# A change to a kernel

A Trainium2 kernel in raw Bass. Each change is traced through the code before it is run; then its result is given, and at the end why.

## The inputs

From the reference program:

~~~python
kernel_name = 'mk_xattn_ffn_d1_seqx_r4_23f5b4'
~~~

The reference program's inputs, by name, type and shape:

~~~text
x: float32 [4, 512, 512]
itok_BxS_13_99985: int32 [4, 512]
ctx_2048: float32 [4, 512, 512]
L0_ffn_w_gate: float32 [2048, 512]
L0_ffn_w_up: float32 [2048, 512]
L0_ffn_w_down: float32 [512, 2048]
L0_ffn_ln_weight: float32 [2048]
~~~

## The kernel

This version passes the check below. Parts that the changes do not touch are left out, as marked.

~~~python
from contextlib import ExitStack
import concourse.bass as bass
from concourse import mybir
ALU = mybir.AluOpType
ACT = mybir.ActivationFunctionType
AXX = mybir.AxisListType.X
F32 = mybir.dt.float32
F16 = mybir.dt.float16
BF16 = mybir.dt.bfloat16
I16 = mybir.dt.int16
I32 = mybir.dt.int32
ABSMAX = bass.bass_isa.ReduceOp.absmax
SUM = bass.bass_isa.ReduceOp.add
P = 128
LN_EPS = 1e-5
RMS_EPS = 1e-6
QUANT_EPS = 1e-5
QMAX = 127.0
# ... lines 19 to 30 left out
):
    T, D = x.shape
    E = experts.shape[0]
    F = w_gate.shape[0]
    KC = D // P
    NT = T // P
    NX = E - 1
    NS = NX + NT
    CPP = T // P
    NC = F // D
# ... lines 41 to 43 left out
    WCH = 2048
    WN = D * F // P // WCH
    assert (T, D, E, F) == (2048, 512, 4, 2048) and experts.shape[1] == D and WN == 4
    ctx = ExitStack()
    with ctx:
# ... lines 49 to 52 left out
        X1 = sb("X1", [P, NT * D], F32)
# ... lines 54 to 77 left out
        wsum = sb("wsum", [P, 3 * WN], F32)
        wtot = sb("wtot", [P, 3 * WN], F32)
        wmean = sb("wmean", [P, 3], F32)
        wscale = sb("wscale", [P, 3], F32)
# ... lines 82 to 133 left out
        lnw = S1[:, 0:F]
        h = S1[:, F:2 * F]
        xi = S1[:, 2 * F:2 * F + D // 2].bitcast(I16)
        xc = S1[:, 2 * F + D:2 * F + 2 * D]
        x_rest = S1[:, 2 * F + 2 * D:].bitcast(BF16)
        qx = [x_rest[:, i * D:(i + 1) * D] for i in range(2)]
        qxT = [x_rest[:, (2 + i) * D:(3 + i) * D].rearrange("p (k t) -> p k t", k=KC) for i in range(2)]
        S0 = STAGE[:, 0:WN * WCH]
        hw = [S0[:, i * F:(i + 1) * F] for i in range(2)]
        qi = S0[:, 2 * F:2 * F + F // 2].bitcast(I16)
        qh = S0[:, 3 * F:4 * F].bitcast(BF16)[:, 0:F]
# ... lines 145 to 147 left out
        res = [CTf[:, F + i * D:F + (i + 1) * D] for i in range(2)]
        junk = CTf[:, F + 2 * D:F + 3 * D].bitcast(BF16)
        g_b = [g_a[:, :], h_a[:, :]]
        oidx = sb("oidx", [P, 2], I32)
        stb = sb("stb", [P, 2, 6], F32)
        mvb = sb("mvb", [P, 2, 2], F32)
        sx = sb("sx", [P, 2, 10], F32)
        sh = sb("sh", [P, 2, 13], F32)
# ... lines 156 to 159 left out
        d_ps, gate_ps, up_ps = bank[0:2], bank[4:6], bank[6:8]
# ... lines 161 to 165 left out
        x_in = [sem(f"x_in{s}") for s in range(NS)]
        w_in = [sem(f"w_in{c}") for c in range(3 * WN)]
        lnw_in = sem("lnw_in")
# ... lines 169 to 198 left out
        y_ok = sem("y_ok")
        added = sem("added")
        merged = sem("merged")
        w_abs = sem("w_abs")
        w_tot = sem("w_tot")
        w_mean = sem("w_mean")
        w_int = sem("w_int")
        w_q = sem("w_q")
        wT_ok = [sem(f"wT_ok{i}") for i in range(2)]
        b_bn = sem("b_bn")
        b_mv = sem("b_mv")
        b_ve = sem("b_ve")
        b_r = sem("b_r")
        b_neg = sem("b_neg")
        b_xc = sem("b_xc")
        b_max = sem("b_max")
        b_inv = sem("b_inv")
        b_f = sem("b_f")
        b_a = sem("b_a")
        b_gu = sem("b_gu")
        b_xi = sem("b_xi")
        b_q = sem("b_q")
        b_qT = [sem(f"b_qT{i}") for i in range(2)]
        gate_ok = sem("gate_ok")
        gu_ok = sem("gu_ok")
        gs_ok = sem("gs_ok")
        hb_ok = sem("hb_ok")
        sq_ok = sem("sq_ok")
        hw_ok = sem("hw_ok")
        hm_ok = sem("hm_ok")
        p_v = sem("p_v")
        p_r = sem("p_r")
        p_rk = sem("p_rk")
        v_m = sem("v_m")
        v_i = sem("v_i")
        v_f = sem("v_f")
        p_a = sem("p_a")
        p_d = sem("p_d")
        qi_ok = sem("qi_ok")
        q_ok = sem("q_ok")
        qT_ok = [sem(f"qT_ok{i}") for i in range(2)]
        d_ok = sem("d_ok")
        res_ok = sem("res_ok")
        oidx_ok = sem("oidx_ok")
        out_ok = [sem(f"out_ok{i}") for i in range(2)]
        stood_apart = sem("stood_apart")
        block = ctx.enter_context(nc.Block())
        def w_chunk(c):
            a = (c % (2 * WN)) * WCH
            return STAGE[:, a:a + WCH]
        def w_dram(c):
            w, j = divmod(c, WN)
# ... lines 251 to 253 left out
        def load(eng, c, parts=range(4)):
            for i in parts:
                if c < 2 * WN:
                    part = slice(i * WCH // D // 4, (i + 1) * WCH // D // 4)
                    to = w_chunk(c).rearrange("p (c h) -> p c h", h=D)[:, part, :]
                    eng.dma_start(to, w_dram(c)[:, part, :]).then_inc(w_in[c], 16)
                else:
                    part = slice(i * WCH // 4, (i + 1) * WCH // 4)
                    eng.dma_start(w_chunk(c)[:, part], w_dram(c)[:, part]).then_inc(w_in[c], 16)
# ... lines 263 to 269 stand in the diff
            return not isinstance(u, int) or 0 <= u < NT
        def past(u, n):
            return not isinstance(u, int) or u >= n
        def col(t, c, n=1):
            return t[:, c:c + n]
        def apart(eng, u):
            if not isinstance(u, int):
                eng.sem_inc(stood_apart, 1)
        @block.sync
        def _(sp):
            sp.dma_start(tok, token_ids.rearrange("(p c) -> p c", p=P)).then_inc(tok_in, 16)
# ... lines 281 to 283 left out
            def slot_xT(s):
                sp.wait_ge(xh_ok, s + 1)
                sp.wait_ge(xl_ok, s + 1)
                if s >= 2:
                    sp.wait_ge(z_ok, s - 1)
                sp.dma_start_transpose(out=xT[s % 2][:, :, :], in_=xhl[s % 2][:, :]).then_inc(xT_ok[s % 2], 16)
            def slot_hT(s):
                sp.wait_ge(hh_ok, s + 1)
                sp.wait_ge(hl_ok, s + 1)
                if s >= 2:
                    sp.wait_ge(y_ok, s - 1)
                sp.dma_start_transpose(out=hT[s % 2][:, :, :], in_=hhl[s % 2][:, :]).then_inc(hT_ok[s % 2], 16)
            def weights_T(c):
                sp.wait_ge(w_q, c + 1)
                if c == 3 * WN - 2:
                    sp.wait_ge(merged, NX)
# ... lines 300 to 302 left out
            def tile_qxT(u, par):
                sp.wait_ge(b_q, u + 1)
                apart(sp, u)
                if past(u, 2):
                    sp.wait_ge(gu_ok, NC * (u - 1))
                    apart(sp, u)
                sp.dma_start_transpose(out=qxT[par], in_=qx[par]).then_inc(b_qT[par], 16)
            def tile_qT(u, par):
                sp.wait_ge(q_ok, u + 1)
                apart(sp, u)
                if past(u, 2):
                    sp.wait_ge(d_ok, u - 1)
                    apart(sp, u)
                else:
                    sp.wait_ge(y_ok, NS)
                sp.dma_start_transpose(out=qT[par], in_=qh).then_inc(qT_ok[par], 16)
            sp.wait_ge(x_in[2], 16)
            load(sp, 0)
            slot_xT(0)
            load(sp, 1)
            slot_xT(1)
            for t in range(NS + 1):
                if t + 2 < NS:
# ... lines 326 to 335 stand in the diff
                if live(u - 1):
                    tile_qT(u - 1, 1 - par)
            for u in range(2):
                step(u, u % 2)
            with sp.Fori(2, NT - 3, 2) as u:
                step(u, 0)
                step(u + 1, 1)
            for u in range(NT - 2, NT + 1):
                step(u, u % 2)
            for i in range(2):
                sp.wait_ge(out_ok[i], 16 * NT // 2)
        @block.gpsimd
        def _(pool):
# ... lines 349 to 361 left out
            def gather(s):
                nc.gpsimd.indirect_dma_start(x_rows(s), None, x,
                                             bass.IndirectOffsetOnAxis(ap=idx[:, s:s + 1], axis=0)
                                             ).then_inc(x_in[s], 16)
            def slot_r(s):
                pool.wait_ge(ln_ve, s + 1)
                if s >= 4:
                    pool.wait_ge(xn_ok, s - 3)
                nc.gpsimd.tensor_tensor(col(rx, s % 4), col(ve, s % 4), half_neg[:, :], ALU.pow).then_inc(ln_r, 1)
            def slot_xl(s):
                pool.wait_ge(xh_ok, s + 1)
                nc.gpsimd.tensor_tensor(xhl[s % 2][:, D:], xn[:, :], xhl[s % 2][:, 0:D], ALU.subtract).then_inc(xl_ok, 1)
            pool.wait_ge(idx_ok, 1)
            gather(0)
            gather(1)
            gather(2)
            pool.wait_ge(nsq_ok, E)
            nc.gpsimd.partition_all_reduce(nsq[:, 4:8], nsq[:, 0:4], P, ABSMAX).then_inc(nmax_ok, 1)
            gather(3)
            gather(4)
            slot_r(0)
            gather(5)
            slot_xl(0)
            slot_r(1)
# ... lines 386 to 410 stand in the diff
                pool.wait_ge(b_r, 2 * u + 1)
                apart(pool, u)
                nc.gpsimd.tensor_scalar(sx[:, par, 2:3], sx[:, par, 1:2], QMAX / QUANT_EPS, 0.0,
                                        ALU.mult, ALU.add).then_inc(b_r, 1)
            def x_steps(u, par):
                pool.wait_ge(b_max, u + 1)
                if past(u, 2):
                    pool.wait_ge(hb_ok, NC * (u - 1))
                apart(pool, u)
                nc.gpsimd.tensor_scalar(sx[:, par, 3:4], sx[:, par, 4:5], sx[:, par, 1:2], QUANT_EPS,
                                        ALU.mult, ALU.max).then_inc(b_a, 1)
                pool.wait_ge(b_a, u + 1)
                apart(pool, u)
                nc.gpsimd.tensor_scalar(sx[:, par, 6:8], wq127[:, 0:2], sx[:, par, 3:4], None,
                                        ALU.mult).then_inc(b_gu, 1)
            def weigh(u, par, c):
                pool.wait_ge(hb_ok, NC * u + c + 1)
                if past(u, 2):
                    pool.wait_ge(qi_ok, u - 1)
                nc.gpsimd.tensor_tensor(hw[par][:, c * D:(c + 1) * D], h[:, c * D:(c + 1) * D],
                                        lnw[:, c * D:(c + 1) * D], ALU.mult).then_inc(hw_ok, 1)
            def h_scalars(u, par):
                s = sh[:, par, :]
                pool.wait_ge(sq_ok, 2 * (u + 1))
                apart(pool, u)
                nc.gpsimd.tensor_scalar(s[:, 2:3], s[:, 0:1], s[:, 1:2], F * RMS_EPS, ALU.add, ALU.add).then_inc(p_v, 1)
                pool.wait_ge(p_v, u + 1)
# ... lines 438 to 440 left out
                nc.gpsimd.tensor_scalar(s[:, 4:5], s[:, 3:4], float(F) ** 0.5 * QMAX / QUANT_EPS, 0.0,
                                        ALU.mult, ALU.add).then_inc(p_rk, 1)
            def h_steps(u, par):
                s = sh[:, par, :]
                pool.wait_ge(v_m, u + 1)
                apart(pool, u)
                nc.gpsimd.tensor_scalar(s[:, 9:10], s[:, 7:8], s[:, 3:4], float(F) ** 0.5, ALU.mult, ALU.mult).then_inc(p_a, 1)
                pool.wait_ge(p_a, 2 * u + 1)
                apart(pool, u)
                nc.gpsimd.tensor_scalar(s[:, 10:11], s[:, 9:10], QUANT_EPS, 0.0, ALU.max, ALU.add).then_inc(p_a, 1)
                pool.wait_ge(p_a, 2 * u + 2)
                if past(u, 2):
                    pool.wait_ge(res_ok, u - 1)
                apart(pool, u)
                nc.gpsimd.tensor_scalar(s[:, 11:12], s[:, 10:11], wq127[:, 2:3], None, ALU.mult).then_inc(p_d, 1)
            def scatter(u, par):
                if past(u, 2):
                    pool.wait_ge(out_ok[par], (u - par) * 8)
                nc.gpsimd.tensor_copy(oidx[:, par:par + 1], idx[:, bass.ds(u + NX, 1)]).then_inc(oidx_ok, 1)
                pool.wait_ge(oidx_ok, u + 1)
                pool.wait_ge(res_ok, u + 1)
# ... lines 462 to 470 stand in the diff
                    h_scalars(u - 1, 1 - par)
                if live(u):
                    weigh(u, par, 0)
                    weigh(u, par, 1)
                if live(u - 1):
                    h_steps(u - 1, 1 - par)
                if live(u):
                    weigh(u, par, 2)
                if live(u + 2):
                    x_scalars(u + 2, par)
                if live(u + 1):
                    x_steps(u + 1, 1 - par)
                if live(u):
                    weigh(u, par, 3)
                if live(u - 3):
                    scatter(u - 3, 1 - par)
# ... lines 487 to 494 left out
        def _(act):
            for n, e in enumerate(EXPERT_ORDER):
# ... lines 497 to 499 left out
                nc.scalar.activation(CTf[:, 0:KC * D], S1[:, e * KC * D:(e + 1) * KC * D], ACT.Square,
                                     accum_out=col(nsq, e)).then_inc(nsq_ok, 1)
            act.wait_ge(scale_ok, 1)
            act.wait_ge(nsq_ok, E)
            def slot_xh(s):
# ... lines 505 to 507 left out
                nc.scalar.activation(xhl[s % 2][:, 0:D], xn[:, :], ACT.Copy).then_inc(xh_ok, 1)
            for g in range(E * KC):
                e, k = EXPERT_ORDER[g // KC], g % KC
                act.wait_ge(ct_ps_ok, g + 1)
                a = e * CE + k * D
                nc.scalar.activation(CT[:, a:a + D], ct_ps[g % NB], ACT.Copy, scale=C_SCALE).then_inc(ct_hi, 1)
                if g in (4, 5):
                    slot_xh(g - 4)
            def load_part(t, part):
                if t in LOAD:
# ... lines 518 to 523 stand in the diff
                    slot_xh(t + 2)
                act.wait_ge(z_ok, t + 1)
                if t:
                    act.wait_ge(h_ok, t)
                nc.scalar.activation(g_a[:, :], z_ps[t % 2], ACT.Silu, scale=Z_SCALE).then_inc(g_ok, 1)
                load_part(t, 1)
                act.wait_ge(h_ok, t + 1)
                if t >= 2:
                    act.wait_ge(hT_ok[t % 2], 16 * (t // 2))
                nc.scalar.activation(hhl[t % 2][:, 0:D], h_a[:, :], ACT.Copy).then_inc(hh_ok, 1)
                load_part(t, 2)
                if t in ABS:
                    c = ABS[t]
                    act.wait_ge(w_in[c], 64)
                    if c:
# ... lines 539 to 579 stand in the diff
                if live(u):
                    act.wait_ge(b_gu, u + 1)
                    silu(u, par, 0)
                if live(u + 1):
                    tile_xi(u + 1, 1 - par)
                if live(u):
                    silu(u, par, 1)
                if live(u - 1):
                    tile_qi(u - 1, 1 - par)
                if live(u):
                    silu(u, par, 2)
                if live(u + 2):
                    tile_xc(u + 2, par)
                if live(u):
                    silu(u, par, 3)
                    square(u, par, 0)
# ... lines 596 to 603 left out
        def _(pe):
# ... lines 605 to 643 left out
            def slot_y(s, par):
                off = pe.value_load(off_i[0:1, bass.ds(s, 1)], min_val=0, max_val=(E - 1) * CE)
                pe.wait_ge(hT_ok[par], 8 * (s - par) + 16)
                if past(s, 2):
                    pe.wait_ge(added, s - 1)
                product(y_ps[par], hT[par], off).then_inc(y_ok, 1)
            for t in range(5):
                if t <= 2:
                    pe.wait_ge(ct_lo, (2 * NB - 1, 2 * NB, E * KC)[t])
                slot_z(t, t % 2)
                if t >= 2:
                    slot_y(t - 2, t % 2)
            with pe.Fori(5, NS - 1, 2) as t:
                slot_z(t, 1)
                slot_y(t - 2, 1)
# ... lines 659 to 665 stand in the diff
                for w, ps, done in ((0, gate_ps, gate_ok), (1, up_ps, gu_ok)):
                    if w == 0 and (past(u, 1) or c >= 2):
                        pe.wait_ge(hb_ok, NC * u + c - 1)
                    block_w = WT[:, w * up0 + c * WCH:w * up0 + (c + 1) * WCH].rearrange(
                        "p (c k i) -> p k c i", c=WCH // D, k=KC)
                    for k in range(KC):
                        last = nc.tensor.matmul(ps[c % 2].rearrange("p (c i) -> p c i", i=P), qxT[par][:, k, :],
                                                block_w[:, k, :, :], start=(k == 0), stop=(k == KC - 1))
                    last.then_inc(done, 1)
            def down(u, par, part):
                if part == 0:
                    pe.wait_ge(qT_ok[par], 8 * (u - par) + 16)
                    if past(u, 2):
                        pe.wait_ge(res_ok, u - 1)
# ... lines 680 to 683 left out
                if part == NC - 1:
                    last.then_inc(d_ok, 1)
            def step(u, par):
                if live(u):
                    gate_up(u, par, 0)
                if live(u - 3):
                    down(u - 3, 1 - par, NC - 1)
                for c in range(1, NC):
                    if live(u):
                        gate_up(u, par, c)
                    if live(u - 2):
                        down(u - 2, par, c - 1)
# ... lines 696 to 703 stand in the diff
            for u in range(2, 4):
                step(u, u % 2)
            with pe.Fori(4, NT - 1, 2) as u:
                step(u, 0)
                step(u + 1, 1)
            for u in range(NT, NT + 3):
                step(u, u % 2)
        @block.vector
        def _(dve):
# ... lines 713 to 735 left out
            src, dst, step = scan[0], scan[1], 1
            while step < CPP:
                link(nc.vector.tensor_tensor(dst[:, :, PAD:], src[:, :, PAD:],
                                             src[:, :, PAD - step:PAD + CPP - step], ALU.add))
                src, dst, step = dst, src, 2 * step
# ... lines 741 to 743 left out
            nc.vector.tensor_scalar(starts[:, 0:NX], cross[:, 4:4 + NX], -1.0, float(T), ALU.mult, ALU.add).then_inc(chain, 1)
            nc.vector.tensor_tensor(pg, src[:, :, PAD - 1:PAD + CPP - 1], bc(cross[:, 0:NX], CPP), ALU.add).then_inc(chain, 1)
# ... lines 746 to 748 left out
            nc.vector.tensor_tensor(val[:, 1:, :], pg, bc(starts[:, 0:NX], CPP), ALU.add).then_inc(chain, 1)
# ... lines 750 to 767 left out
            nc.vector.tensor_tensor(hi_tok, hi_f, bc(tpos, NT), ALU.mult).then_inc(hot_ok, 1)
# ... lines 769 to 793 left out
            nc.vector.tensor_scalar(RR, bits[:, 0:1].bitcast(F32), 2.0**64, None, ALU.mult).then_inc(chain, 1)
# ... lines 795 to 797 left out
            nc.vector.reciprocal(IR, RR).then_inc(chain, 1)
            nc.vector.reciprocal(IB, BB).then_inc(chain, 1)
            done[0] += 2
            dve.wait_ge(chain, done[0])
            nc.vector.tensor_scalar(C_SCALE, IR, 2.0**14, None, ALU.mult).then_inc(chain, 1)
            nc.vector.tensor_scalar(Z_SCALE, RR, 2.0**-14 / XN_SCALE, None, ALU.mult).then_inc(chain, 1)
            nc.vector.tensor_scalar(H_SCALE, RR, IB, 2.0**-9 / XN_SCALE, ALU.mult, ALU.mult).then_inc(chain, 1)
            done[0] += 3
            dve.wait_ge(chain, done[0])
            nc.vector.tensor_scalar(Y_SCALE, RR, BB, 2.0**-19, ALU.mult, ALU.mult).then_inc(scale_ok, 1)
# ... lines 808 to 811 left out
            nc.vector.tensor_scalar(off_i[:, NX:], s1[0:1, :], float(CE), None, ALU.mult).then_inc(off_ok, 1)
            def group_lo(g):
# ... lines 814 to 816 left out
                nc.vector.scalar_tensor_tensor(CT[:, a + KC * D:a + (KC + 1) * D], ct_ps[g % NB], C_SCALE,
                                               CT[:, a:a + D], ALU.mult, ALU.subtract).then_inc(ct_lo, 1)
            def slot_stats(s):
# ... lines 820 to 822 left out
                nc.vector.bn_stats(st[:, s % 2, :], x_rows(s)).then_inc(ln_bn, 1)
# ... lines 824 to 826 left out
                nc.vector.bn_aggr(mv[:, s % 4, :], st[:, s % 2, :]).then_inc(ln_mv, 1)
# ... lines 828 to 830 left out
                nc.vector.tensor_scalar(col(ve, s % 4), mv[:, s % 4, 1:2], LN_EPS, XN_SCALE**-2,
                                        ALU.add, ALU.mult).then_inc(ln_ve, 1)
            def slot_xn(s):
# ... lines 834 to 837 left out
                nc.vector.tensor_scalar(xn[:, :], x_rows(s), mv[:, s % 4, 0:1], col(rx, s % 4),
                                        ALU.subtract, ALU.mult).then_inc(xn_ok, 1)
            def slot_add(s):
                dve.wait_ge(y_ok, s + 1)
                dve.wait_ge(xn_ok, s + 1)
                if s < NX:
                    nc.vector.tensor_scalar(y_extra[s], y_ps[s % 2], col(mask, s), None, ALU.mult).then_inc(added, 1)
                else:
                    nc.vector.scalar_tensor_tensor(x_rows(s), y_ps[s % 2], col(mask, s), x_rows(s),
                                                   ALU.mult, ALU.add).then_inc(added, 1)
# ... lines 848 to 861 left out
            nc.vector.tensor_scalar(hot[:, 0:NX - 1, :], er[:, 1:, :], -1.0, 1.0, ALU.mult, ALU.add).then_inc(chain, 1)
            nc.vector.tensor_tensor(s2, t1[:, 0, :], t1[:, 1, :], ALU.add).then_inc(chain, 1)
            done[0] += 2
            dve.wait_ge(chain, done[0])
            link(nc.vector.tensor_tensor(s2, s2, t1[:, 2, :], ALU.add))
            nc.vector.tensor_scalar(mask[:, NX:], s2, 0.0, Y_SCALE, ALU.is_equal, ALU.mult).then_inc(mask_ok, 1)
            link(nc.vector.tensor_tensor(t1[:, 0:NX - 1, :], t1[:, 0:NX - 1, :], hot[:, 0:NX - 1, :], ALU.mult))
            link(nc.vector.tensor_reduce(xsum[:, 0:NX], t1, AXX, ALU.add))
            nc.vector.tensor_scalar(mask[:, 0:NX], xsum[:, 0:NX], Y_SCALE, None, ALU.mult).then_inc(mask_ok, 1)
            link(nc.vector.tensor_scalar(gt, gt, -1.0, 1.0, ALU.mult, ALU.add))
# ... lines 872 to 878 stand in the diff
                    slot_stats(t + 3)
                if t < NS:
                    dve.wait_ge(g_ok, t + 1)
                    if t:
                        dve.wait_ge(hh_ok, t)
                        dve.wait_ge(hl_ok, t)
                    nc.vector.scalar_tensor_tensor(h_a[:, :], z_ps[t % 2], H_SCALE, g_a[:, :],
                                                   ALU.mult, ALU.mult).then_inc(h_ok, 1)
                if t >= 3:
                    slot_add(t - 3)
                if t < NS:
                    dve.wait_ge(hh_ok, t + 1)
                    nc.vector.tensor_tensor(hhl[t % 2][:, D:], h_a[:, :], hhl[t % 2][:, 0:D], ALU.subtract).then_inc(hl_ok, 1)
                if t - 1 in QUANT:
                    c = QUANT[t - 1]
                    dve.wait_ge(w_int, c + 1)
                    if c >= 2:
                        dve.wait_ge(wT_ok[c % 2], 16 * (c // 2))
                    nc.vector.tensor_scalar(w_tern[c % 2][:, :], w_chunk(c).bitcast(I32), 1.0, -1.0,
                                            ALU.min, ALU.max).then_inc(w_q, 1)
                if t + 1 in QUANT and QUANT[t + 1] % WN == 0:
                    w = QUANT[t + 1] // WN
                    dve.wait_ge(w_tot, w + 1)
                    link(nc.vector.tensor_reduce(col(wmean, w), wtot[:, w * WN:(w + 1) * WN], AXX, ALU.add))
                    link(nc.vector.tensor_scalar(col(wmean, w), col(wmean, w), 1.0 / (D * F), QUANT_EPS,
# ... lines 904 to 910 stand in the diff
                        if b:
                            dve.wait_ge(merged, b)
                        tau = dve.value_load(tau_i[0:1, b:b + 1], min_val=0, max_val=(NT - 1) * D)
# ... lines 914 to 1011 stand in the diff
                if live(u + 2):
                    tile_stats(u + 2, par)
                if live(u - 1):
                    hidden_max(u - 1, 1 - par, 1)
                if live(u + 2):
                    tile_mean(u + 2, par)
                if live(u - 1):
                    hidden_both(u - 1, 1 - par)
                if live(u + 2):
                    tile_var(u + 2, par)
                if live(u - 1):
                    hidden_inv(u - 1, 1 - par)
# ... lines 1024 to 1029 stand in the diff
                    result(u - 3, 1 - par)
                if live(u):
                    hidden(u, par, 2)
                if live(u + 2):
                    tile_max(u + 2, par)
                if live(u - 1):
                    hidden_q(u - 1, 1 - par)
                if live(u + 2):
                    tile_inv(u + 2, par)
                if live(u):
                    hidden(u, par, 3)
# ... lines 1041 to 1047 stand in the diff
                step(u + 1, 1)
            for u in range(NT - 2, NT + 3):
                step(u, u % 2)
def kernel(x, itok_BxS_13_99985, ctx_2048, L0_ffn_w_gate, L0_ffn_w_up, L0_ffn_w_down, L0_ffn_ln_weight):
    import numpy as np
    import concourse.bacc as bacc
    from concourse.bass_utils import run_bass_kernel_spmd
# ... lines 1055 to 1071 left out
~~~

## The check

Each version is built for the chip and then run in the instruction-level simulator with its race detector on. The run must end, and the outputs must be finite and agree with the reference within bounds. A version can fail by a data race, a semaphore race, a deadlock, NaN or inf, wrong values, a read of memory that it has not written, or a refusal by the build. The simulator fills memory that was never written with NaN and refuses most reads of bytes that still belong to an earlier tile. The race detector takes semaphore waits and drains, with what follows from them, as order. Queue order serves between TensorE's matmuls and transposes, except in the row-tile case below; on another engine it does not order a compute instruction's write after an earlier compute instruction's read, whatever the distance. It also counts as data races, when nothing orders them, two engines on one PSUM bank and 32-partition quadrant, reads included; two matmuls from different row tiles of one tiling mode into one bank and quadrant; and two Pool instructions in which different Q7 cores both read or both write the same 16 partitions, the cores being counted from each operand's start partition. A wait on an engine's compute instruction covers its earlier compute instructions. Most reads of SBUF or PSUM bytes last written under another tensor's name are refused, padding included.

## Change 1, to the kernel above

~~~diff
--- before.py
+++ after.py
@@ -263,7 +263,7 @@
         def x_rows(s):
             return x_extra[s] if s < NX else X1[:, (s - NX) * D:(s - NX + 1) * D]
         ABS = {1 + c: c for c in range(3 * WN)}
-        QUANT = {5 + c if c < 3 * WN - 2 else NS - 3 * WN + c: c for c in range(3 * WN)}
+        QUANT = {5 + c if c < 3 * WN - 2 else NS - 1 - 3 * WN + c: c for c in range(3 * WN)}
         LOAD = {c - 2: c for c in range(2, 2 * WN)} | {c - WN * 2 + 7: c for c in range(2 * WN, 3 * WN)}
         EXPERT_ORDER = [1, 2, 3, 0]
         def live(u):
@@ -326,10 +326,10 @@
                     slot_xT(t + 2)
                 if t < NS:
                     slot_hT(t)
+                if t == NS - 1:
+                    tile_qxT(0, 0)
                 if t - 1 in QUANT:
                     weights_T(QUANT[t - 1])
-            sp.dma_start(lnw, ln_weight.partition_broadcast(P)).then_inc(lnw_in, 16)
-            tile_qxT(0, 0)
             def step(u, par):
                 if live(u + 1):
                     tile_qxT(u + 1, 1 - par)
@@ -386,25 +386,6 @@
             gather(6)
             slot_xl(1)
             slot_r(2)
-            gathered = [7]
-            for t in range(NS + 1):
-                if t + 3 < NS:
-                    slot_r(t + 3)
-                for _ in range(2 if t < 8 else 0):
-                    if gathered[0] < NS:
-                        gather(gathered[0])
-                        gathered[0] += 1
-                if t + 2 < NS:
-                    slot_xl(t + 2)
-                if t in QUANT:
-                    c = QUANT[t]
-                    pool.wait_ge(w_mean, c // WN + 1)
-                    nc.gpsimd.tensor_scalar(w_chunk(c).bitcast(I32), w_chunk(c), col(wscale, c // WN), 0.0,
-                                            ALU.mult, ALU.add).then_inc(w_int, 1)
-                if t + 1 in QUANT and QUANT[t + 1] % WN == 0:
-                    c = QUANT[t + 1]
-                    pool.wait_ge(w_abs, c + WN)
-                    nc.gpsimd.partition_all_reduce(wtot[:, c:c + WN], wsum[:, c:c + WN], P, SUM).then_inc(w_tot, 1)
             def x_scalars(u, par):
                 pool.wait_ge(b_ve, u + 1)
                 nc.gpsimd.tensor_tensor(sx[:, par, 1:2], sx[:, par, 0:1], half_neg[:, :], ALU.pow).then_inc(b_r, 1)
@@ -462,9 +443,29 @@
                 apart(pool, u)
                 nc.gpsimd.indirect_dma_start(out, bass.IndirectOffsetOnAxis(ap=oidx[:, par:par + 1], axis=0),
                                              res[par], None).then_inc(out_ok[par], 16)
-            x_scalars(0, 0)
-            x_steps(0, 0)
-            x_scalars(1, 1)
+            gathered = [7]
+            for t in range(NS + 1):
+                if t + 3 < NS:
+                    slot_r(t + 3)
+                for _ in range(2 if t < 8 else 0):
+                    if gathered[0] < NS:
+                        gather(gathered[0])
+                        gathered[0] += 1
+                if t + 2 < NS:
+                    slot_xl(t + 2)
+                if t in QUANT:
+                    c = QUANT[t]
+                    pool.wait_ge(w_mean, c // WN + 1)
+                    nc.gpsimd.tensor_scalar(w_chunk(c).bitcast(I32), w_chunk(c), col(wscale, c // WN), 0.0,
+                                            ALU.mult, ALU.add).then_inc(w_int, 1)
+                if t + 1 in QUANT and QUANT[t + 1] % WN == 0:
+                    c = QUANT[t + 1]
+                    pool.wait_ge(w_abs, c + WN)
+                    nc.gpsimd.partition_all_reduce(wtot[:, c:c + WN], wsum[:, c:c + WN], P, SUM).then_inc(w_tot, 1)
+                if t == NS - 2:
+                    x_scalars(0, 0)
+                    x_scalars(1, 1)
+                    x_steps(0, 0)
             pool.wait_ge(lnw_in, 16)
             def step(u, par):
                 if live(u - 1):
@@ -518,6 +519,36 @@
                     if part == 0 and LOAD[t] >= 2 * WN:
                         act.wait_ge(w_q, LOAD[t] - 2 * WN + 1)
                     load(act, LOAD[t], (part,))
+            def tile_xc(u, par):
+                act.wait_ge(b_neg, u + 1)
+                if past(u, 1):
+                    act.wait_ge(b_xi, u)
+                nc.scalar.activation(xc, X1[:, bass.ds(u * D, D)], ACT.Identity, bias=sx[:, par, 5:6]).then_inc(b_xc, 1)
+            def tile_xi(u, par):
+                act.wait_ge(b_f, u + 1)
+                if past(u, 1):
+                    act.wait_ge(b_q, u)
+                nc.scalar.activation(xi, xc, ACT.Copy, scale=sx[:, par, 9:10]).then_inc(b_xi, 1)
+            def silu(u, par, c):
+                act.wait_ge(gate_ok, NC * u + c + 1)
+                if past(u, 1) or c >= 2:
+                    act.wait_ge(hb_ok, NC * u + c - 1)
+                nc.scalar.activation(g_b[c % 2], gate_ps[c % 2], ACT.Silu, scale=sx[:, par, 6:7]).then_inc(gs_ok, 1)
+            def square(u, par, half):
+                if isinstance(u, int) and u == 0:
+                    act.wait_ge(y_ok, NS)
+                act.wait_ge(hb_ok, NC * u + 2 * (half + 1))
+                if past(u, 1) or half:
+                    act.wait_ge(sq_ok, 2 * u + half)
+                if past(u, 2):
+                    act.wait_ge(p_v, u - 1)
+                nc.scalar.activation(junk, h[:, half * F // 2:(half + 1) * F // 2], ACT.Square,
+                                     accum_out=sh[:, par, half:half + 1]).then_inc(sq_ok, 1)
+            def tile_qi(u, par):
+                act.wait_ge(v_f, u + 1)
+                if past(u, 1):
+                    act.wait_ge(q_ok, u)
+                nc.scalar.activation(qi, hw[par], ACT.Copy, scale=sh[:, par, 12:13]).then_inc(qi_ok, 1)
             for t in range(NS):
                 load_part(t, 0)
                 if t + 2 < NS:
@@ -539,41 +570,15 @@
                         act.wait_ge(w_abs, c)
                     nc.scalar.activation(w_junk, w_chunk(c), ACT.Abs, accum_out=col(wsum, c)).then_inc(w_abs, 1)
                 load_part(t, 3)
-            def tile_xc(u, par):
-                act.wait_ge(b_neg, u + 1)
-                if past(u, 1):
-                    act.wait_ge(b_xi, u)
-                nc.scalar.activation(xc, X1[:, bass.ds(u * D, D)], ACT.Identity, bias=sx[:, par, 5:6]).then_inc(b_xc, 1)
-            def tile_xi(u, par):
-                act.wait_ge(b_f, u + 1)
-                if past(u, 1):
-                    act.wait_ge(b_q, u)
-                nc.scalar.activation(xi, xc, ACT.Copy, scale=sx[:, par, 9:10]).then_inc(b_xi, 1)
-            def silu(u, par, c):
-                act.wait_ge(gate_ok, NC * u + c + 1)
-                if past(u, 1) or c >= 2:
-                    act.wait_ge(hb_ok, NC * u + c - 1)
-                nc.scalar.activation(g_b[c % 2], gate_ps[c % 2], ACT.Silu, scale=sx[:, par, 6:7]).then_inc(gs_ok, 1)
-            def square(u, par, half):
-                act.wait_ge(hb_ok, NC * u + 2 * (half + 1))
-                if past(u, 1) or half:
-                    act.wait_ge(sq_ok, 2 * u + half)
-                if past(u, 2):
-                    act.wait_ge(p_v, u - 1)
-                nc.scalar.activation(junk, h[:, half * F // 2:(half + 1) * F // 2], ACT.Square,
-                                     accum_out=sh[:, par, half:half + 1]).then_inc(sq_ok, 1)
-            def tile_qi(u, par):
-                act.wait_ge(v_f, u + 1)
-                if past(u, 1):
-                    act.wait_ge(q_ok, u)
-                nc.scalar.activation(qi, hw[par], ACT.Copy, scale=sh[:, par, 12:13]).then_inc(qi_ok, 1)
+                if t == NS - 5:
+                    act.wait_ge(w_q, 2 * WN)
+                    act.dma_start(lnw, ln_weight.partition_broadcast(P)).then_inc(lnw_in, 16)
+                if t == NS - 2:
+                    tile_xc(0, 0)
+                    tile_xi(0, 0)
+                    tile_xc(1, 1)
             act.wait_ge(hl_ok, NS)
             act.wait_ge(hh_ok, NS)
-            tile_xc(0, 0)
-            tile_xi(0, 0)
-            tile_xc(1, 1)
-            act.wait_ge(y_ok, NS)
-            act.wait_ge(w_q, 3 * WN)
             def step(u, par):
                 if live(u - 1):
                     square(u - 1, 1 - par, 1)
@@ -659,7 +664,6 @@
                 slot_z(t + 1, 0)
                 slot_y(t - 1, 0)
             slot_y(NS - 2, 1)
-            slot_y(NS - 1, 0)
             def gate_up(u, par, c):
                 if c == 0:
                     pe.wait_ge(b_qT[par], 8 * (u - par) + 16)
@@ -696,8 +700,12 @@
             for i in range(2):
                 pe.wait_ge(wT_ok[i], 16 * WN)
             pe.wait_ge(w_abs, 3 * WN)
-            for u in range(2):
-                step(u, u)
+            gate_up(0, 0, 0)
+            gate_up(0, 0, 1)
+            slot_y(NS - 1, 0)
+            gate_up(0, 0, 2)
+            gate_up(0, 0, 3)
+            step(1, 1)
             for i in range(2):
                 pe.wait_ge(wT_ok[i], 16 * 3 * WN // 2)
             pe.wait_ge(added, NS)
@@ -872,7 +880,82 @@
             link(nc.vector.tensor_reduce(xsum[:, NX:], gt[:, :, 1:NT], AXX, ALU.add))
             link(nc.vector.tensor_scalar(tau_i[:, :], xsum[0:1, NX:], float(D), None, ALU.mult))
             dve.wait_ge(mask_ok, 2)
-            for t in range(NS + 3):
+            def tile_stats(u, par):
+                if past(u, 2):
+                    dve.wait_ge(b_mv, u - 1)
+                nc.vector.bn_stats(stb[:, par, :], X1[:, bass.ds(u * D, D)]).then_inc(b_bn, 1)
+            def tile_mean(u, par):
+                dve.wait_ge(b_bn, u + 1)
+                if past(u, 2):
+                    dve.wait_ge(b_xc, u - 1)
+                apart(dve, u)
+                nc.vector.bn_aggr(mvb[:, par, :], stb[:, par, :]).then_inc(b_mv, 1)
+            def tile_var(u, par):
+                dve.wait_ge(b_mv, u + 1)
+                if past(u, 2):
+                    dve.wait_ge(b_r, 2 * (u - 1))
+                nc.vector.tensor_scalar(sx[:, par, 5:6], mvb[:, par, 0:1], -1.0, None, ALU.mult).then_inc(b_neg, 1)
+                nc.vector.tensor_scalar(sx[:, par, 0:1], mvb[:, par, 1:2], LN_EPS, None, ALU.add).then_inc(b_ve, 1)
+            def tile_max(u, par):
+                dve.wait_ge(b_xc, u + 1)
+                if past(u, 2):
+                    dve.wait_ge(b_a, u - 1)
+                nc.vector.tensor_reduce(sx[:, par, 4:5], xc, AXX, ALU.max, apply_absolute_value=True).then_inc(b_max, 1)
+            def tile_inv(u, par):
+                dve.wait_ge(b_max, u + 1)
+                nc.vector.reciprocal(sx[:, par, 8:9], sx[:, par, 4:5]).then_inc(b_inv, 1)
+            def tile_factor(u, par):
+                dve.wait_ge(b_inv, u + 1)
+                dve.wait_ge(b_r, 2 * (u + 1))
+                nc.vector.tensor_scalar(sx[:, par, 9:10], sx[:, par, 8:9], QMAX, sx[:, par, 2:3],
+                                        ALU.mult, ALU.min).then_inc(b_f, 1)
+            def tile_qx(u, par):
+                dve.wait_ge(b_xi, u + 1)
+                if past(u, 2):
+                    dve.wait_ge(b_qT[par], 8 * (u - par))
+                nc.vector.tensor_copy(qx[par], xi).then_inc(b_q, 1)
+            def hidden(u, par, c):
+                dve.wait_ge(gs_ok, NC * u + c + 1)
+                dve.wait_ge(gu_ok, NC * u + c + 1)
+                if past(u, 1):
+                    dve.wait_ge(sq_ok, 2 * u - 1 + c // 2)
+                    dve.wait_ge(hw_ok, NC * (u - 1) + c + 1)
+                nc.vector.scalar_tensor_tensor(h[:, c * D:(c + 1) * D], up_ps[c % 2], sx[:, par, 7:8], g_b[c % 2],
+                                               ALU.mult, ALU.mult).then_inc(hb_ok, 1)
+            def hidden_max(u, par, half):
+                dve.wait_ge(hw_ok, NC * u + 2 * (half + 1))
+                if past(u, 2):
+                    dve.wait_ge(v_m, u - 1)
+                nc.vector.tensor_reduce(sh[:, par, 5 + half:6 + half], hw[par][:, half * F // 2:(half + 1) * F // 2],
+                                        AXX, ALU.max, apply_absolute_value=True).then_inc(hm_ok, 1)
+            def hidden_both(u, par):
+                s = sh[:, par, :]
+                dve.wait_ge(hm_ok, 2 * (u + 1))
+                if past(u, 2):
+                    dve.wait_ge(p_a, 2 * (u - 1))
+                nc.vector.tensor_tensor(s[:, 7:8], s[:, 5:6], s[:, 6:7], ALU.max).then_inc(v_m, 1)
+            def hidden_inv(u, par):
+                s = sh[:, par, :]
+                dve.wait_ge(v_m, u + 1)
+                nc.vector.reciprocal(s[:, 8:9], s[:, 7:8]).then_inc(v_i, 1)
+            def hidden_factor(u, par):
+                s = sh[:, par, :]
+                dve.wait_ge(v_i, u + 1)
+                dve.wait_ge(p_rk, u + 1)
+                nc.vector.tensor_scalar(s[:, 12:13], s[:, 8:9], QMAX, s[:, 4:5], ALU.mult, ALU.min).then_inc(v_f, 1)
+            def hidden_q(u, par):
+                dve.wait_ge(qi_ok, u + 1)
+                if past(u, 1):
+                    dve.wait_ge(qT_ok[1 - par], 8 * (u + par))
+                nc.vector.tensor_copy(qh, qi).then_inc(q_ok, 1)
+            def result(u, par):
+                dve.wait_ge(d_ok, u + 1)
+                dve.wait_ge(p_d, u + 1)
+                if past(u, 2):
+                    dve.wait_ge(out_ok[par], 8 * (u - par))
+                nc.vector.scalar_tensor_tensor(res[par], d_ps[par], sh[:, par, 11:12], X1[:, bass.ds(u * D, D)],
+                                               ALU.mult, ALU.add).then_inc(res_ok, 1)
+            for t in range(NS + 2):
                 if t + 2 < NS:
                     slot_xn(t + 2)
                 if t + 3 < NS:
@@ -904,7 +987,7 @@
                                                  ALU.mult, ALU.max))
                     link(nc.vector.tensor_scalar(col(wq127, w), col(wmean, w), 1.0 / QMAX, None, ALU.mult))
                     nc.vector.reciprocal(col(wscale, w), col(wmean, w)).then_inc(w_mean, 1)
-                if t == NS - 2:
+                if t == NS - 3:
                     dve.wait_ge(xn_ok, NS)
                     dve.wait_ge(added, t - 2)
                     for b in range(NX):
@@ -914,98 +997,24 @@
                         tile = X1[:, bass.ds(tau, D)]
                         nc.vector.tensor_tensor(tile, tile, y_extra[b], ALU.add).then_inc(merged, 1)
                     dve.wait_ge(merged, NX)
-            def tile_stats(u, par):
-                if past(u, 2):
-                    dve.wait_ge(b_mv, u - 1)
-                nc.vector.bn_stats(stb[:, par, :], X1[:, bass.ds(u * D, D)]).then_inc(b_bn, 1)
-            def tile_mean(u, par):
-                dve.wait_ge(b_bn, u + 1)
-                if past(u, 2):
-                    dve.wait_ge(b_xc, u - 1)
-                apart(dve, u)
-                nc.vector.bn_aggr(mvb[:, par, :], stb[:, par, :]).then_inc(b_mv, 1)
-            def tile_var(u, par):
-                dve.wait_ge(b_mv, u + 1)
-                if past(u, 2):
-                    dve.wait_ge(b_r, 2 * (u - 1))
-                nc.vector.tensor_scalar(sx[:, par, 5:6], mvb[:, par, 0:1], -1.0, None, ALU.mult).then_inc(b_neg, 1)
-                nc.vector.tensor_scalar(sx[:, par, 0:1], mvb[:, par, 1:2], LN_EPS, None, ALU.add).then_inc(b_ve, 1)
-            def tile_max(u, par):
-                dve.wait_ge(b_xc, u + 1)
-                if past(u, 2):
-                    dve.wait_ge(b_a, u - 1)
-                nc.vector.tensor_reduce(sx[:, par, 4:5], xc, AXX, ALU.max, apply_absolute_value=True).then_inc(b_max, 1)
-            def tile_inv(u, par):
-                dve.wait_ge(b_max, u + 1)
-                nc.vector.reciprocal(sx[:, par, 8:9], sx[:, par, 4:5]).then_inc(b_inv, 1)
-            def tile_factor(u, par):
-                dve.wait_ge(b_inv, u + 1)
-                dve.wait_ge(b_r, 2 * (u + 1))
-                nc.vector.tensor_scalar(sx[:, par, 9:10], sx[:, par, 8:9], QMAX, sx[:, par, 2:3],
-                                        ALU.mult, ALU.min).then_inc(b_f, 1)
-            def tile_qx(u, par):
-                dve.wait_ge(b_xi, u + 1)
-                if past(u, 2):
-                    dve.wait_ge(b_qT[par], 8 * (u - par))
-                nc.vector.tensor_copy(qx[par], xi).then_inc(b_q, 1)
-            def hidden(u, par, c):
-                dve.wait_ge(gs_ok, NC * u + c + 1)
-                dve.wait_ge(gu_ok, NC * u + c + 1)
-                if past(u, 1):
-                    dve.wait_ge(sq_ok, 2 * u - 1 + c // 2)
-                    dve.wait_ge(hw_ok, NC * (u - 1) + c + 1)
-                nc.vector.scalar_tensor_tensor(h[:, c * D:(c + 1) * D], up_ps[c % 2], sx[:, par, 7:8], g_b[c % 2],
-                                               ALU.mult, ALU.mult).then_inc(hb_ok, 1)
-            def hidden_max(u, par, half):
-                dve.wait_ge(hw_ok, NC * u + 2 * (half + 1))
-                if past(u, 2):
-                    dve.wait_ge(v_m, u - 1)
-                nc.vector.tensor_reduce(sh[:, par, 5 + half:6 + half], hw[par][:, half * F // 2:(half + 1) * F // 2],
-                                        AXX, ALU.max, apply_absolute_value=True).then_inc(hm_ok, 1)
-            def hidden_both(u, par):
-                s = sh[:, par, :]
-                dve.wait_ge(hm_ok, 2 * (u + 1))
-                if past(u, 2):
-                    dve.wait_ge(p_a, 2 * (u - 1))
-                nc.vector.tensor_tensor(s[:, 7:8], s[:, 5:6], s[:, 6:7], ALU.max).then_inc(v_m, 1)
-            def hidden_inv(u, par):
-                s = sh[:, par, :]
-                dve.wait_ge(v_m, u + 1)
-                nc.vector.reciprocal(s[:, 8:9], s[:, 7:8]).then_inc(v_i, 1)
-            def hidden_factor(u, par):
-                s = sh[:, par, :]
-                dve.wait_ge(v_i, u + 1)
-                dve.wait_ge(p_rk, u + 1)
-                nc.vector.tensor_scalar(s[:, 12:13], s[:, 8:9], QMAX, s[:, 4:5], ALU.mult, ALU.min).then_inc(v_f, 1)
-            def hidden_q(u, par):
-                dve.wait_ge(qi_ok, u + 1)
-                if past(u, 1):
-                    dve.wait_ge(qT_ok[1 - par], 8 * (u + par))
-                nc.vector.tensor_copy(qh, qi).then_inc(q_ok, 1)
-            def result(u, par):
-                dve.wait_ge(d_ok, u + 1)
-                dve.wait_ge(p_d, u + 1)
-                if past(u, 2):
-                    dve.wait_ge(out_ok[par], 8 * (u - par))
-                nc.vector.scalar_tensor_tensor(res[par], d_ps[par], sh[:, par, 11:12], X1[:, bass.ds(u * D, D)],
-                                               ALU.mult, ALU.add).then_inc(res_ok, 1)
-            dve.wait_ge(added, NS)
-            dve.wait_ge(w_q, 2 * WN)
-            tile_stats(0, 0)
-            tile_stats(1, 1)
-            tile_mean(0, 0)
-            tile_mean(1, 1)
-            tile_var(0, 0)
-            tile_var(1, 1)
-            tile_max(0, 0)
-            tile_inv(0, 0)
-            tile_factor(0, 0)
-            tile_qx(0, 0)
-            tile_max(1, 1)
-            tile_inv(1, 1)
-            tile_factor(1, 1)
-            dve.wait_ge(w_q, 3 * WN)
-            dve.wait_ge(y_ok, NS)
+                if t == NS - 2:
+                    dve.wait_ge(added, NX + 2)
+                    dve.wait_ge(merged, NX)
+                    dve.wait_ge(w_q, 2 * WN)
+                    tile_stats(0, 0)
+                    tile_stats(1, 1)
+                    tile_mean(0, 0)
+                    tile_mean(1, 1)
+                    tile_var(0, 0)
+                    tile_var(1, 1)
+                    tile_max(0, 0)
+                    tile_inv(0, 0)
+                    tile_factor(0, 0)
+                if t == NS - 1:
+                    tile_qx(0, 0)
+                    tile_max(1, 1)
+                    tile_inv(1, 1)
+                    tile_factor(1, 1)
             def step(u, par):
                 if live(u):
                     hidden(u, par, 0)
@@ -1024,6 +1033,8 @@
                     hidden_factor(u - 1, 1 - par)
                 if live(u):
                     hidden(u, par, 1)
+                if isinstance(u, int) and u == 0:
+                    slot_add(NS - 1)
                 if live(u + 1):
                     tile_qx(u + 1, 1 - par)
                 if live(u - 3):
@@ -1041,7 +1052,11 @@
                     hidden_max(u, par, 0)
                 if live(u + 2):
                     tile_factor(u + 2, par)
-            for u in range(4):
+            dve.wait_ge(added, NS - 1)
+            dve.wait_ge(w_q, 3 * WN)
+            step(0, 0)
+            dve.wait_ge(added, NS)
+            for u in range(1, 4):
                 step(u, u % 2)
             with dve.Fori(4, NT - 3, 2) as u:
                 step(u, 0)
~~~

### Trace

1. Hunks, in order, with NS = 19, NT = 16, NX = 3, WN = 4, NC = 4.
- `QUANT`: chunks 10 and 11 move from t = 17, 18 to t = 16, 17.
- SP: the `lnw` load leaves SP; `tile_qxT(0, 0)` moves to t = 18, before `weights_T(11)`.
- Pool: the main loop moves below the helper definitions; `x_scalars(0)`, `x_scalars(1)`, `x_steps(0)` run at t = 17.
- ACT: helpers move up; `square` gains a `y_ok` wait for u = 0; `lnw` is loaded at t = 14; `tile_xc(0)`, `tile_xi(0)`, `tile_xc(1)` run at t = 17; the waits `y_ok, NS` and `w_q, 3 * WN` go.
- PE: `slot_y(18)` moves between `gate_up(0, 0, 1)` and `gate_up(0, 0, 2)`.
- DVE: loop length 21 instead of 22; merge at t = 16; first tiles prepared at t = 17 and 18; `slot_add(18)` moves into `step(0)`; the waits are regrouped.

2. QUANT counts. Chunks 0..9 sit at 5..14 and 10, 11 at 16, 17, with no duplicate key. Pool scales chunk 10 at t = 16 and 11 at t = 17. DVE quantises at 17 and 18, and SP transposes at 17 and 18. For chunk 11 DVE waits `wT_ok[1]` >= 80, five transposes (1, 3, 5, 7, 9), the last issued by SP at t = 15. For chunk 10, `wT_ok[0]` >= 80 is chunks 0, 2, 4, 6, 8. Both are met. SP at t = 17 also waits `merged, NX`; DVE merges at t = 16. No cycle here.

3. Earlier merge. At t = 16 `slot_xn(18)` is issued first, so `dve.wait_ge(xn_ok, NS)` can reach 19 and covers the earlier statistics reads. `slot_add(13)` precedes the merge, so `added` reaches 14 = t - 2. Could `tau` select a tile whose `slot_add` is still to come? Yes, for slots 14..18, but both operations add into the same tile, and `dve.wait_ge(merged, NX)` separates the merge's write from the later read-modify-write. All normalisation reads of X1 precede it through `xn_ok`. The sum is the same up to rounding.

4. First tiles on DVE, t = 17. `added` >= 5 means slots 0..4, hence X1 tiles 0 and 1; `merged` >= 3 handles extras; `w_q` >= 8 releases chunks 4..7. `tile_max(0)` waits `b_xc` 1. ACT reaches `tile_xc(0)` after its own t = 17 body, which needs `h_ok` 18, issued earlier in this DVE trip. `b_neg` 1 comes from `tile_var(0)`, also earlier. `tile_factor(0)` needs `b_r` 2, from Pool's `x_scalars(0)`. Pool gets there after scaling chunk 11, whose `w_mean` was made at t = 12. Putting `x_scalars(1)` next makes `b_r` 4 in the order the waits expect (2u + 1 = 3 within it), since `tile_var(1)` is issued before `tile_max(0)`. `x_steps(0)` waits `b_max` 1, which does not depend on it. Closed.

5. Aliases in STAGE. `w_chunk(c)` uses (c % 8) * 2048. `lnw`, `h`, `xi`, `xc` and `x_rest` are views of S1; S0 is the first 8192 columns, chunks 0..3 and 8..11. The definition of S1 is left out; the passing code's `w_q, 2 * WN` gate agrees with its holding chunks 4..7. Is any view written before chunk 7 is read for the last time? ACT loads `lnw` after `act.wait_ge(w_q, 2 * WN)`, DVE t = 13, ahead of ACT t = 14 and independent of it. `xc` and `xi` follow the same ACT wait, and `qx` the DVE wait. Pool reads `lnw` only after `lnw_in` 16, the full count that the Trainium skill's DMA page requires.

6. S0 without ACT's `w_q, 3 * WN`. Does something write `hw` or `qi` over chunks 8..11 too early? `weigh(0, ...)` waits `hb_ok`, from `hidden(0, ...)`, after DVE's `dve.wait_ge(w_q, 3 * WN)`. `qi` waits `v_f`, and `qh` waits `qi_ok`, both later in that chain. No early write remains.

7. CTf without ACT's general `y_ok, NS`. `junk` is a CTf view, and the late `slot_y(18)` still reads CT. `square(0, 0, 0)` and `square(0, 0, 1)` both have literal u = 0, so each waits `y_ok` 19; later squares are behind them on ACT with `sq_ok` waits. `qT` is guarded by SP's `sp.wait_ge(y_ok, NS)`, and `res` comes after `d_ok`. `g_b` reuses `g_a` and `h_a`: ACT's waits on `hl_ok` and `hh_ok` 19 remain, and `hl(18)` follows the DVE read of `g_a`. Closed.

8. `xc` and `xi` chain. `tile_xi(0)` needs `b_f` 1, the end of DVE t = 17. `tile_xc(1)` waits `b_xi` 1, after both `tile_max(0)` and `tile_xi(0)` have read `xc`. DVE t = 18 then needs `g_ok` 19, which ACT can give after t = 17. `tile_qx(0)` waits `b_xi` 1; `tile_xi(1)` in ACT's step 0 waits `b_q` 1 before overwriting `xi`.

9. Transposes on SP, t = 18. `slot_hT(18)` needs `hl_ok` 19 and `y_ok` 17. `slot_y(16)` needs `added` 15, given by DVE t = 17. `tile_qxT(0)` needs `b_q` 1, after DVE's chunk 11. Could DVE wait for SP's later `weights_T(11)`? DVE's waits at t = 18 stop at `wT_ok[1]` 80. The transposes share SP, so no second transposing stream appears; `lnw` on ACT is a plain DMA.

10. PE and DVE around slot 18. PE runs `slot_y(17)`, then `gate_up(0, 0, 0)` and `(0, 0, 1)`, which need `b_qT[0]` 16 but no `hb_ok`. `slot_y(18)` needs `hT_ok[0]` 8 * 18 + 16 = 160, ten transposes, and `added` 17. DVE gives `added` 17 at t = 19 and 18 at t = 20, waiting `y_ok` 18 only. Step 0 on DVE runs `hidden(0)`, `hidden(1)`, then `slot_add(18)` with `y_ok` 19. `gate_up(0, 0, 2)` waits `hb_ok` 1, already given by `hidden(0)`. No cycle. The old static `step(0)` contained just these four `gate_up` calls.

11. The rest of step 0. DVE's `tile_qx(1)` needs `b_xi` 2; ACT's `tile_xi(1)` needs `b_f` 2, made at DVE t = 18 with `b_r` 4. Pool's `x_scalars(2)` follows `hb_ok` 3, which DVE gives before `tile_factor(2)`. `tile_stats(2)` reads slot 5, covered by `added` 18. X1 tile 15 is read much later, after `dve.wait_ge(added, NS)`.

12. PSUM. `gate_ps` is banks 4..5 and `up_ps` 6..7. Does `gate_up(0)` now overlap pending reads of `y_ps`? Previously `b_qT` implied `added` 19; now slots 16, 17 and 18 may be pending. The lines that place `z_ps` and `y_ps` are left out. If z shared these banks, `b_q` would cover it, because `tile_qx(0)` follows `h(18)` on DVE. For y, `pe.wait_ge(added, NS)` stands before the first `down`; no printed line shows y in 4..7. A conflict is not shown.

13. Weighing. No fault follows from the printed lines. The riskiest access is `gate_up(0, 0, 0)` beside unfinished `y_ps` work, whose bank placement is hidden; next is `square`'s `junk` over CT, closed by `act.wait_ge(y_ok, NS)`. The forecast is a pass, with the bank placement as the remaining doubt.

Verdict before the run: it passes the check (chance of passing: 77 in 100).

### Result

The version passed the check.

## Why change 1 passed

A near version deadlocked:

~~~text
DeadlockException: Deadlock detected!
simulate(): machine quiescent with 6 timeline(s) still parked — deadlock:
  Core 0: DVE waits for an instruction of its own.
  The program has branches, so an instruction said to be still to come may never run.
  Core 0: DVE is stuck at I-3160 (EventSemaphore, just before kernel.py:846): added (Sem170) is 0 and must be >= 19. DVE I-3231 (TensorScalarPtr, kernel.py:852) would add 1, but comes 42 instructions after this wait, on the same engine; 18 more instructions would add to it.
[cut]
~~~

From that version to this one:

~~~diff
--- before.py
+++ after.py
@@ -956,6 +956,4 @@
                 nc.vector.scalar_tensor_tensor(res[par], d_ps[par], sh[:, par, 11:12], X1[:, bass.ds(u * D, D)],
                                                ALU.mult, ALU.add).then_inc(res_ok, 1)
-            dve.wait_ge(added, NS)
-            dve.wait_ge(w_q, 2 * WN)
             for t in range(NS + 2):
                 if t + 2 < NS:
@@ -1001,4 +999,7 @@
                     dve.wait_ge(merged, NX)
                 if t == NS - 2:
+                    dve.wait_ge(added, NX + 2)
+                    dve.wait_ge(merged, NX)
+                    dve.wait_ge(w_q, 2 * WN)
                     tile_stats(0, 0)
                     tile_stats(1, 1)
@@ -1052,5 +1053,9 @@
                 if live(u + 2):
                     tile_factor(u + 2, par)
-            for u in range(4):
+            dve.wait_ge(added, NS - 1)
+            dve.wait_ge(w_q, 3 * WN)
+            step(0, 0)
+            dve.wait_ge(added, NS)
+            for u in range(1, 4):
                 step(u, u % 2)
             with dve.Fori(4, NT - 3, 2) as u:
~~~

The easiest place to break was the Vector engine's `added` gating, because `slot_add`, which raises `added`, runs on that same engine. The rule comes from the code and the message: an engine cannot pass a wait whose increments come only from its own later instructions.

In the near version `dve.wait_ge(added, NS)` stood before `for t in range(NS + 2):`. All 19 `slot_add` calls lay behind it, and the message shows `added` at 0, needing 19, with the first increment 42 instructions later on DVE.

Here the gates sit where the count can be reached. At t = 17, `dve.wait_ge(added, NX + 2)` asks for 5 when slots 0 to 14 are already issued; slots 3 and 4 are X1 tiles 0 and 1, which `tile_stats` reads. After t = 20, slots 0 to 17 are issued, so `dve.wait_ge(added, NS - 1)` asks for 18. `slot_add(18)` runs inside `step(0, 0)`, and only then does `dve.wait_ge(added, NS)` ask for 19. `slot_y(NS - 1, 0)` sits after `gate_up(0, 0, 1)` and before `gate_up(0, 0, 2)`, whose `hb_ok` 1 comes from `hidden(0, 0, 0)`, ahead of `slot_add(18)`. Before the change, the 22-trip loop issued all 19 adds ahead of the wait for 19.

On a chip. No chip run of this version is shown, and a pass in the simulator leaves that open.

The trace in hindsight. The forecast was right. Steps 4 and 10 decided it: `added` 5 at t = 17, 17 and 18 at t = 19 and 20, 19 inside step 0.

Step 10 is false in "DVE gives `added` 17 at t = 19 and 18 at t = 20, waiting `y_ok` 18 only": `slot_add` also waits `xn_ok`, and t = 19 waits `y_ok` 17. Both are already satisfiable, so its conclusion stands.

Step 12's bank placement and step 5's S1 definition rested on left-out lines. The pass settles for the simulator that neither gives a conflict in this run.

To carry over. When a consumer's start-up is moved into the producer's loop, recount each semaphore wait at its new place against the increments that the same engine has already issued there.
